# Embedding, feature-map attention, prototype layer, rotary attention and ternary MLP

A Trainium2 kernel in raw Bass, and a series of changes to it. Each change is traced through the code, then its result is given.

The kernel takes 16 tiles of 128 tokens through five stages: E (embedding gathers and their norm), P (feature-map attention), F (prototypes), R (causal rotary attention) and M (an MLP with ternary weights). The stages are skewed by `SKEW`, so step `s.i` works on tile `s.i - SKEW[stage]` of each stage, from step -1 to step 18. Every compute engine runs its own `step` over the same steps, and named semaphores that count by tile order the engines against one another. The eight banks of `PS` are shared by the stages; scores and MLP products both use banks 2 and 3. In the first and last steps, where few stages are active, `idle` issues products of zeros on the tensor queue as filler, into bank 3 or bank 7 by `spare`.

## The inputs

The reference program's inputs, by name, type and shape:

~~~text
x: int32 [16, 128]
mask_BS_i1_0: int32 [16, 128]
itok_BS_0_511: int32 [16, 128]
L0_tok_word_emb: float32 [30522, 256]
L0_tok_pos_emb: float32 [128, 256]
L0_tok_type_emb: float32 [2, 256]
L0_tok_ln_gamma: float32 [256]
L0_tok_ln_beta: float32 [256]
L0_attn_Wq: float32 [256, 256]
L0_attn_bq: float32 [256]
L0_attn_Wk: float32 [256, 256]
L0_attn_bk: float32 [256]
L0_attn_Wv: float32 [256, 256]
L0_attn_bv: float32 [256]
L0_attn_Wo: float32 [256, 256]
L0_attn_bo: float32 [256]
L0_attn_Wfc: float32 [256, 256]
L0_attn_bfc: float32 [256]
L0_attn_proj: float32 [44, 16]
L0_ffn_prototypes: float32 [32, 256]
L0_ffn_B: float32 [32, 16, 256]
L0_ffn_A: float32 [32, 256, 16]
L0_ffn_bias: float32 [32, 256]
L0_ffn_temp: float32 []
L1_attn_Wq: float32 [256, 256]
L1_attn_Wk: float32 [256, 256]
L1_attn_Wv: float32 [256, 256]
L1_attn_Wo: float32 [256, 256]
L1_ffn_W1: float32 [1024, 256]
L1_ffn_b1: float32 [1024]
L1_ffn_W2: float32 [256, 1024]
L1_ffn_b2: float32 [256]
~~~

## The kernel

This version passes the check below. Parts that the changes do not touch are left out, as marked.

~~~python
from contextlib import ExitStack
import numpy as np
import concourse.bass as bass
from concourse import mybir
ALU = mybir.AluOpType
ACT = mybir.ActivationFunctionType
F32 = mybir.dt.float32
F16 = mybir.dt.float16
BF16 = mybir.dt.bfloat16
I32 = mybir.dt.int32
U32 = mybir.dt.uint32
AX_X = mybir.AxisListType.X
P = 128
D = 256
KC = D // P
TILES = 16
H = 16
DH = D // H
M = 44
HP = H // 2
MP = 2 * M
VA = DH + 1
PROTO = 32
RANK = 16
R2 = PROTO * RANK
F1 = 1024
FC = F1 // P
VOCAB, POS, TYPES = 30522, 128, 2
FEATURE_EPS = 1e-4
EMB_EPS, LN_EPS, QUANT_EPS = 1e-12, 1e-5, 1e-5
HIDDEN_SCORE = -1e30
SLOT = 64
PARTS = 3 * DH
KEYS = H * SLOT + DH
SPLIT_W = KEYS + H * SLOT
WS = 256.0
SKEW = {"E": -1, "P": 0, "F": 1, "R": 2, "M": 3}
FIRST_STEP, LAST_STEP = -1, TILES - 1 + SKEW["M"]
LOOP_FROM, LOOP_TO = SKEW["M"] + 1, TILES - 2
class Step:
    def __init__(self, i):
        self.i = i
        self.static = isinstance(i, int)
        self.first = self.static and i == FIRST_STEP
    def has(self, stage):
        return not self.static or 0 <= self.i - SKEW[stage] < TILES
    def tile(self, stage):
        return self.i - SKEW[stage]
    def before(self, stage):
        t = self.i - SKEW[stage]
        return min(max(t, 0), TILES) if self.static else t
    def after(self, stage):
        return self.before(stage) + (1 if self.has(stage) else 0)
    def next_gather(self):
        return not self.static or 0 <= self.i + 2 < TILES
def wait(eng, sem, count):
    if not (isinstance(count, int) and count <= 0):
        eng.wait_ge(sem, count)
def program(nc, A, out):
    with ExitStack() as ctx:
        def sb(name, shape, dt=F32):
            return ctx.enter_context(nc.sbuf_tensor(name, shape, dt))
        def sem(name):
            return ctx.enter_context(nc.semaphore(name))
        PS = ctx.enter_context(nc.psum_tensor("PS", [P, 8, 512], F32))
# ... lines 66 to 83 left out
        ident = sb("ident", [P, P])
        ident_b = sb("ident_b", [P, P], BF16)
        ident_h = sb("ident_h", [P, P], F16)
        idle_w = sb("idle_w", [P, P], F16)
        idle_x = sb("idle_x", [P, 240], F16)
        head_row = sb("head_row", [H, H, P], F16)
        pair_mask = sb("pair_mask", [MP, HP, 2 * VA])
        protoT = sb("protoT", [P, KC, PROTO])
# ... lines 92 to 110 left out
        SPLITS = {"wqkT": (wqkT, 2 * D), "wvT": (wvT, D), "fbT": (fbT, R2), "protoT2": (protoT2, PROTO),
                  "rwqk": (rwqk, 2 * D), "rwv": (rwv, D)}
        whi = {k: sb(f"{k}_hi", [P, KC, n], F16) for k, (_, n) in SPLITS.items()}
        wlo = {k: sb(f"{k}_lo", [P, KC, n], F16) for k, (_, n) in SPLITS.items()}
        w1 = sb("w1", [P, KC * F1])
        w2 = sb("w2", [P, FC * D])
        wneg = sb("wneg", [P, F1])
        w1q = sb("w1q", [P, KC, F1], F16)
        w2q = sb("w2q", [P, FC, D], F16)
        absum = sb("absum", [P, 2])
        thr = sb("thr", [P, 4])
# ... lines 122 to 124 left out
        def slots(o):
            return split[:, 0:2 * H * SLOT].rearrange("p (h s) -> p h s", s=SLOT)[:, :, o:o + DH]
        def h_of(t):
            return hres[:, bass.ds(t, 1), :].rearrange("p a n -> p (a n)")
# ... lines 129 to 133 left out
        LNS = ("E", "P", "F", "R", "M")
# ... lines 135 to 137 left out
        xn = {x: sb(f"xn{x}", [P, D]) for x in "PFRM"}
        xhi = {x: sb(f"xhi{x}", [P, KC, P], F16) for x in "PFRM"}
        xlo = {x: sb(f"xlo{x}", [P, KC, P], F16) for x in "PFRM"}
        qkT = sb("qkT", [P, 4, P])
        sqT = sb("sqT", [P, 4, P])
# ... lines 143 to 177 left out
        rot = sb("rot", [P, 2 * H, DH])
        split = sb("split", [P, SPLIT_W], F16)
        vhi = sb("vhi", [P, H, VA], F16)
        vlo = sb("vlo", [P, H, VA], F16)
        rT = sb("rT", [P, 2 * H // 2, P], F16)
        negmax = sb("negmax", [P, H], F16)
        negmaxT = sb("negmaxT", [H, P], F16)
        phi = sb("phi", [P, 4, 4, P], F16)
        pfull = sb("pfull", [P, 4, 4, P])
        plo = sb("plo", [P, 4, 4, P], F16)
        rden = sb("rden", [P, H])
        rout = sb("rout", [P, D])
        roT = sb("roT", [P, KC, P])
        mh = sb("mh", [P, FC, P])
        mhi = sb("mhi", [P, FC, P], F16)
        mlo = sb("mlo", [P, FC, P], F16)
        hb = sb("hb", [P, D])
        outb = sb("outb", [P, D])
# ... lines 196 to 222 left out
        s2_ps = sem("s2_ps"); phi_ok = sem("phi_ok"); plo_ok = sem("plo_ok"); pv_ps = sem("pv_ps"); ro_ok = sem("ro_ok")
        roT_ps = sem("roT_ps"); roT_ok = sem("roT_ok"); wo_ps = sem("wo_ps"); hR_ok = sem("hR_ok")
        xlo_ok = {x: sem(f"xlo_ok_{x}") for x in "PFRM"}; whi_ok = sem("whi_ok"); wlo_ok = sem("wlo_ok")
        idle_ok = sem("idle_ok"); m_ps = sem("m_ps"); mh_ok = sem("mh_ok"); mlo_ok = sem("mlo_ok"); hb_ok = sem("hb_ok")
        y2_ps = sem("y2_ps"); out_ok = sem("out_ok"); stored = sem("stored")
        N_LOAD = {"E": 2, "P": 8, "F": 5, "R": 5, "M": 4}
        G_CONST, V_CONST = 14, 9
# ... lines 230 to 232 left out
            def get(x, dst, src):
                sp.dma_start(dst, src).then_inc(load[x], 16)
# ... lines 235 to 267 left out
        def _(g):
            def held(sem_, count):
                wait(g, sem_, count)
                g.sem_inc(g_held, 1)
            tables = (A["word"], A["pos"], A["type"])
            def gather(t):
                held(idx_ok, t)
                g.tensor_copy(idx[:, :].unsqueeze(2), ids[:, :, bass.ds(t, 1)]).then_inc(idx_ok, 1)
                held(idx_ok, t + 1)
                for k in range(3):
                    g.indirect_dma_start(emb[:, k, :], None, tables[k],
                                         bass.IndirectOffsetOnAxis(idx[:, k:k + 1], 0)).then_inc(gathered, 16)
# ... lines 280 to 288 left out
            g.wait_ge(g_const, 10)
            g.affine_select(out=ident[:, :], in_=ident[:, :], compare_op=ALU.not_equal, fill=1.0, base=0,
                            pattern=[[-1, P]], channel_multiplier=1).then_inc(g_const, 1)
            g.affine_select(out=half_sq[:, :, :], in_=half_sq[:, :, :], compare_op=ALU.is_ge, fill=0.0, base=0,
                            pattern=[[P, KC], [-DH, H]], channel_multiplier=1).then_inc(g_const, 1)
            g.affine_select(out=mask_f[:, 0, :], in_=mask_f[:, 0, :], compare_op=ALU.is_ge, fill=HIDDEN_SCORE,
                            base=0, pattern=[[-1, P]], channel_multiplier=1).then_inc(g_const, 1)
            g.affine_select(out=mask_f[:, 1, :], in_=mask_f[:, 1, :], compare_op=ALU.is_ge, fill=HIDDEN_SCORE,
# ... lines 297 to 305 left out
            def ln_power(x, t, eps_col):
                wait(g, ln_v[x], 3 * t + 2)
                g.tensor_tensor(rstd[x][:, 0:1], mv[x][:, 1:2], consts[:, eps_col:eps_col + 1], ALU.add)\
                    .then_inc(ln_g[x], 1)
                wait(g, ln_g[x], 2 * t + 1)
                g.tensor_tensor(rstd[x][:, 1:2], rstd[x][:, 0:1], consts[:, 0:1], ALU.pow).then_inc(ln_g[x], 1)
            def step(s):
                if s.has("R"):
                    t = s.tile("R")
                    wait(g, rope_ok, 3 * t + 3)
                    wait(g, rothi_ok, 3 * t)
                    g.tensor_tensor(rot[:, :, :].rearrange("p h d -> p (h d)"), rc[:, :], rs[:, :], ALU.add)\
                        .then_inc(rot_ok, 1)
                if s.has("E"):
                    t = s.tile("E")
                    wait(g, gathered, 48 * t + 48)
                    g.tensor_tensor(esum1[:, :], emb[:, 0, :], emb[:, 1, :], ALU.add).then_inc(e_sum, 1)
                    wait(g, e_sum, 2 * t + 1)
                    g.tensor_tensor(esum[:, :], esum1[:, :], emb[:, 2, :], ALU.add).then_inc(e_sum, 1)
                if s.has("R"):
                    t = s.tile("R")
                    wait(g, rothi_ok, 3 * t + 1)
                    g.tensor_tensor(slots(32), rot[:, :, :], slots(16), ALU.subtract).then_inc(rotlo_ok, 1)
                if s.has("M"):
                    t = s.tile("M")
                    if s.static and t == 0:
                        g.wait_ge(load["M"], 16 * N_LOAD["M"])
                    wait(g, hR_ok, t + 1)
                    wait(g, out_ok, t)
                    g.tensor_tensor(hb[:, :], h_of(t), b2[:, :], ALU.add).then_inc(hb_ok, 1)
                    wait(g, mh_ok, 2 * t + 2)
                    wait(g, y2_ps, t)
                    g.tensor_tensor(mlo[:, :, :], mh[:, :, :], mhi[:, :, :], ALU.subtract).then_inc(mlo_ok, 1)
                if s.has("F"):
                    t = s.tile("F")
                    wait(g, near_ok, t + 1)
                    g.tensor_tensor(dist[:, :], near[:, :], halves[:, :], ALU.pow).then_inc(dist_ok, 1)
                if s.has("E"):
                    t = s.tile("E")
                    ln_power("E", t, 1)
                    wait(g, ln_v["E"], 3 * t + 3)
                    g.tensor_tensor(escaled[:, :], ehat[:, :], gamma[:, :], ALU.mult).then_inc(e_out, 1)
                    wait(g, e_out, 2 * t + 1)
                    g.tensor_tensor(h_of(t), escaled[:, :], beta[:, :], ALU.add).then_inc(e_out, 1)
                if s.has("E"):
                    t = s.tile("E")
                    if s.first:
                        ln_power("P", t, 2)
                    if s.next_gather():
                        gather(t + 1)
                    if not s.first:
                        ln_power("P", t, 2)
                if s.has("F"):
                    ln_power("R", s.tile("F"), 2)
                if s.has("P"):
                    ln_power("F", s.tile("P"), 2)
                if s.has("R"):
                    ln_power("M", s.tile("R"), 2)
# ... lines 364 to 370 left out
        def _(v):
            def held(sem_, count):
                wait(v, sem_, count)
                v.sem_inc(v_held, 1)
            def bc(ap, shape):
                return ap.to_broadcast(shape)
# ... lines 377 to 385 left out
            def norm_sums(x, t, src, sem_, count):
                held(sem_, count)
                v.bn_stats(stats[x][:, :], src).then_inc(ln_v[x], 1)
            def norm_join(x, t):
                held(ln_v[x], 3 * t + 1)
                v.bn_aggr(mv[x][:, :], stats[x][:, :]).then_inc(ln_v[x], 1)
            def norm_stats(x, t, src, sem_, count):
                norm_sums(x, t, src, sem_, count)
                norm_join(x, t)
            def norm_apply(x, t, src, dst):
                wait(v, ln_g[x], 2 * t + 2)
                v.tensor_scalar(dst, src, mv[x][:, 0:1], rstd[x][:, 1:2], ALU.subtract, ALU.mult)\
                    .then_inc(ln_v[x], 1)
            def td(bank):
                return PS[:, bank:bank + 2, 0:8 * M].rearrange("p b (h m) -> p b h m", m=M)
            def heads(tile_):
                return tile_[:, :].rearrange("p (b h m) -> p b h m", b=2, m=M)
            def per_head(ap):
                return bc(ap.rearrange("p (b h) -> p b h", b=2).unsqueeze(3), [P, 2, 8, M])
            def setup_p():
                v.wait_ge(proj_in, 16 * 8)
                v.tensor_scalar(proj[:, :], proj[:, :], 0.5, None, ALU.mult).then_inc(s_const, 1)
                v.memset(va[:, :, :], 1.0).then_inc(s_const, 1)
                v.wait_ge(s_const, 2)
                v.wait_ge(wof_ps, 3)
                v.tensor_copy(wof[:, :, :], PS[:, 4:6, 0:D]).then_inc(wof_ok, 1)
                v.wait_ge(load["P"], 16 * N_LOAD["P"])
                v.tensor_tensor(bof[:, :], PS[:, 6, 0:D], bfc[:, :], ALU.add).then_inc(wof_ok, 1)
                v.wait_ge(wof_ok, 2)
            def split_weights(name, n):
                v.wait_ge(whi_ok, n)
                v.scalar_tensor_tensor(out=wlo[name][:, :, :], in0=SPLITS[name][0][:, :, :], scalar=WS,
                                       in1=whi[name][:, :, :], op0=ALU.mult, op1=ALU.subtract).then_inc(wlo_ok, 1)
# ... lines 419 to 434 left out
                split_weights("fbT", 3)
                split_weights("protoT2", 4)
            def setup_constants():
                v.memset(idle_w[:, :], 0.0).then_inc(idle_ok, 1)
                v.memset(idle_x[:, :], 0.0).then_inc(idle_ok, 1)
                v.memset(split[:, :], 0.0).then_inc(tern_abs, 1)
                v.memset(vhi[:, :, :], 1.0).then_inc(tern_abs, 1)
                v.memset(vlo[:, :, :], 0.0).then_inc(tern_abs, 1)
            def setup_masks():
                v.wait_ge(g_const, 17)
                v.tensor_copy(ident_b[:, :], ident[:, :]).then_inc(tern_abs, 1)
                v.tensor_copy(ident_h[:, :], ident[:, :]).then_inc(tern_abs, 1)
                v.tensor_copy(head_row[:, :, :], bc(ident[0:H, 0:H].unsqueeze(2), [H, H, P])).then_inc(tern_abs, 1)
                v.tensor_copy(mask_qk[:, :, :], bc(mask_f[:, 0:1, :], [P, 4, P])).then_inc(tern_abs, 1)
                v.tensor_copy(mask_kq[:, :, :], bc(mask_f[:, 1:2, :], [P, 4, P])).then_inc(tern_abs, 1)
            def setup_r():
                v.wait_ge(load["R"], 16 * N_LOAD["R"])
                for table in (rope_cos, rope_sin):
                    v.tensor_scalar(table[:, 0:D], table[:, 0:D], 0.25 / WS, None, ALU.mult).then_inc(tern_abs, 1)
                    v.tensor_scalar(table[:, D:], table[:, D:], 1.0 / WS, None, ALU.mult).then_inc(tern_abs, 1)
            def abs_sum(k, w):
                v.wait_ge(load["M"], 16 * N_LOAD["M"])
                v.tensor_reduce(absum[:, k:k + 1], w[:, :], AX_X, ALU.add, apply_absolute_value=True)\
                    .then_inc(tern_abs, 1)
            def thresholds():
                v.wait_ge(tern_ps, 1)
                v.tensor_scalar(thr[:, 0:2], PS[:, 6, 0:2], 1.0 / (D * F1), QUANT_EPS, ALU.mult, ALU.add)\
                    .then_inc(tern, 1)
                v.wait_ge(tern, 1)
                v.tensor_scalar(thr[:, 2:4], thr[:, 0:2], -0.5, None, ALU.mult).then_inc(tern, 1)
                v.wait_ge(tern, 2)
                v.tensor_scalar(thr[:, 0:2], thr[:, 0:2], 0.5, None, ALU.mult).then_inc(tern, 1)
                v.wait_ge(tern, 3)
            def quantise(k, half):
                w, q = ((w1, w1q), (w2, w2q))[k]
                o, n = half * F1, 3 + 4 * k + 2 * half
                v.wait_ge(tern, n)
                v.tensor_scalar(wneg[:, :], w[:, o:o + F1], thr[:, 2 + k:3 + k], None, ALU.is_lt).then_inc(tern, 1)
                v.wait_ge(tern, n + 1)
                v.scalar_tensor_tensor(out=q[:, :, :].rearrange("p c n -> p (c n)")[:, o:o + F1], in0=w[:, o:o + F1],
                                       scalar=thr[:, k:k + 1], in1=wneg[:, :], op0=ALU.is_gt, op1=ALU.subtract)\
                    .then_inc(tern, 1)
            def setup_between(step_, place):
                if step_ == 1:
                    if place == 0:
                        setup_r()
                    elif place == 1:
                        split_weights("rwqk", 5)
                    elif place == 2:
                        split_weights("rwv", 6)
                    else:
                        abs_sum(place - 3, (w1, w2)[place - 3])
                elif step_ == 2 and place != 2:
                    quantise(*{0: (0, 0), 1: (0, 1), 3: (1, 0), 4: (1, 1)}[place])
            def x_lo(x, t, bank):
                wait(v, xT_ok[x], t + 1)
                v.tensor_tensor(xlo[x][:, :, :], PS[:, bank, 0:D].rearrange("p (c n) -> p c n", c=KC),
                                xhi[x][:, :, :], ALU.subtract).then_inc(xlo_ok[x], 1)
            def by_head(ap):
                return ap.rearrange("p (h d) -> p h d", d=DH)
            def step(s):
                if s.has("M"):
                    t = s.tile("M")
                    wait(v, xT_ps["M"], t)
                    norm_apply("M", t, h_of(t), xn["M"][:, :])
                if s.has("P"):
                    t = s.tile("P")
# ... lines 502 to 507 left out
                if s.has("R"):
                    t = s.tile("R")
# ... lines 510 to 512 left out
                if s.has("M"):
                    x_lo("M", s.tile("M"), 1)
# ... lines 515 to 520 left out
                if s.has("F"):
                    x_lo("F", s.tile("F"), 5)
                if s.has("R"):
                    t = s.tile("R")
# ... lines 525 to 528 left out
                if s.has("P"):
                    t = s.tile("P")
# ... lines 531 to 536 left out
                if s.has("P"):
                    t = s.tile("P")
# ... lines 539 to 543 left out
                if s.has("E"):
                    t = s.tile("E")
                    norm_stats("E", t, esum[:, :], e_sum, 2 * t + 2)
                if s.has("P"):
                    t = s.tile("P")
# ... lines 549 to 553 left out
                if s.has("F"):
                    t = s.tile("F")
# ... lines 556 to 559 left out
                if s.has("R"):
                    t = s.tile("R")
# ... lines 562 to 565 left out
                if s.has("F"):
                    t = s.tile("F")
# ... lines 568 to 575 left out
                if s.has("P"):
                    t = s.tile("P")
# ... lines 578 to 582 left out
                if s.has("R"):
                    t = s.tile("R")
                    wait(v, s1_ps, t + 1)
                    wait(v, nmT_ps, t)
                    v.tensor_reduce(negmax[:, :].rearrange("p (c j) -> p j c", j=4),
                                    PS[:, 0:4, :].rearrange("p j (c k) -> p j c k", c=4), AX_X, ALU.max,
                                    negate=True).then_inc(rmax_ok, 1)
                if s.has("E"):
                    t = s.tile("E")
                    norm_apply("E", t, esum[:, :], ehat[:, :])
                if s.has("F"):
                    t = s.tile("F")
# ... lines 595 to 597 left out
                if s.has("P"):
                    t = s.tile("P")
# ... lines 600 to 609 left out
                if s.has("F"):
                    t = s.tile("F")
# ... lines 612 to 628 left out
                if s.has("M"):
                    t = s.tile("M")
                    wait(v, y2_ps, t + 1)
                    wait(v, hb_ok, t + 1)
                    wait(v, stored, 16 * t)
                    v.tensor_tensor(outb[:, :], PS[:, 6, 0:D], hb[:, :], ALU.add).then_inc(out_ok, 1)
                if s.has("E"):
                    t = s.tile("E")
                    norm_stats("P", t, h_of(t), e_out, 2 * t + 2)
                if s.has("F"):
                    t = s.tile("F")
# ... lines 640 to 642 left out
                if s.has("E"):
                    t = s.tile("E")
                    wait(v, xT_ps["P"], t)
                    norm_apply("P", t, h_of(t), xn["P"][:, :])
                if s.has("P"):
                    t = s.tile("P")
# ... lines 649 to 654 left out
                if s.has("R"):
                    t = s.tile("R")
# ... lines 657 to 660 left out
                if s.has("F"):
                    t = s.tile("F")
                    wait(v, hgT_ps, 2 * t + 2)
                    v.tensor_copy(gT[:, :], PS[0:PROTO, 6, 0:P]).then_inc(hgT_ok, 1)
                if s.has("R"):
                    t = s.tile("R")
# ... lines 667 to 670 left out
                if s.has("P"):
                    t = s.tile("P")
# ... lines 673 to 679 left out
                if s.has("F"):
                    t = s.tile("F")
# ... lines 682 to 684 left out
                if s.has("R"):
                    t = s.tile("R")
# ... lines 687 to 693 left out
                if s.has("F"):
                    t = s.tile("F")
                    norm_stats("R", t, h_of(t), hF_ok, t + 1)
                if s.has("F"):
                    t = s.tile("F")
                    wait(v, xT_ps["R"], t)
                    norm_apply("R", t, h_of(t), xn["R"][:, :])
                if s.has("E"):
                    t = s.tile("E")
                    wait(v, v_ps, t)
                    x_lo("P", t, 0)
                if s.has("P"):
                    t = s.tile("P")
# ... lines 707 to 711 left out
                if s.has("F"):
                    t = s.tile("F")
                    wait(v, rv_ps, t)
                    x_lo("R", t, 1)
                if s.has("R"):
                    t = s.tile("R")
                    wait(v, wo_ps, t + 1)
                    v.tensor_tensor(h_of(t), PS[:, 5, 0:D], h_of(t), ALU.add).then_inc(hR_ok, 1)
                if s.has("P"):
                    t = s.tile("P")
                    norm_sums("F", t, h_of(t), hP_ok, 2 * t + 2)
                if s.has("R"):
                    t = s.tile("R")
                    norm_sums("M", t, h_of(t), hR_ok, t + 1)
                if s.has("P"):
                    norm_join("F", s.tile("P"))
                if s.has("R"):
                    norm_join("M", s.tile("R"))
                if s.has("P"):
                    t = s.tile("P")
# ... lines 732 to 752 left out
        def _(a):
            def copy(dst, src, bias=0.0):
                return a.activation(dst, src, ACT.Identity if bias else ACT.Copy, bias=bias)
            def x_hi(x, t, bank, reader):
                wait(a, xT_ps[x], t + 1)
                wait(a, reader, t)
                copy(xhi[x][:, :, :], PS[:, bank, 0:D].rearrange("p (c n) -> p c n", c=KC)).then_inc(xT_ok[x], 1)
            def split_weights(name):
                a.activation(whi[name][:, :, :], SPLITS[name][0][:, :, :], ACT.Copy, scale=WS).then_inc(whi_ok, 1)
            def step(s):
                if s.has("F"):
                    x_hi("F", s.tile("F"), 5, proto_ps)
                if s.has("R"):
                    t = s.tile("R")
# ... lines 767 to 772 left out
                if s.has("M"):
                    x_hi("M", s.tile("M"), 1, m_ps)
                if s.has("P"):
                    t = s.tile("P")
# ... lines 777 to 779 left out
                if s.has("R"):
                    t = s.tile("R")
# ... lines 782 to 787 left out
                if s.has("F"):
                    t = s.tile("F")
# ... lines 790 to 793 left out
                if s.has("M"):
                    t = s.tile("M")
                    wait(a, m_ps, t + 1)
                    wait(a, mlo_ok, t)
                    for m in range(FC):
                        last = a.activation(mh[:, m, :], PS[:, 2 + m // 4, m % 4 * P:(m % 4 + 1) * P], ACT.Relu,
                                            bias=b1[:, m:m + 1])
                    last.then_inc(mh_ok, 1)
                    wait(a, mh_ok, 2 * t + 1)
                    wait(a, y2_ps, t)
                    copy(mhi[:, :, :], mh[:, :, :]).then_inc(mh_ok, 1)
                if s.has("R"):
                    t = s.tile("R")
                    wait(a, rT_ps, t + 1)
                    wait(a, s2_ps, t)
                    copy(rT[:, HP:, :].rearrange("p c n -> p (c n)"), PS[:, 1, :].bitcast(F16)).then_inc(rkT_ok, 1)
                if s.has("P"):
                    t = s.tile("P")
# ... lines 812 to 821 left out
                if s.has("R"):
                    t = s.tile("R")
                    wait(a, nmT_ps, t + 1)
                    wait(a, s2_ps, t)
                    copy(negmaxT[:, :], PS[0:H, 0, 0:P // 2].bitcast(F16)).then_inc(nmT_ok, 1)
                if s.has("F"):
                    t = s.tile("F")
# ... lines 829 to 831 left out
                if s.has("P"):
                    t = s.tile("P")
# ... lines 834 to 836 left out
                if s.has("R"):
                    t = s.tile("R")
# ... lines 839 to 846 left out
                if s.has("P"):
                    t = s.tile("P")
# ... lines 849 to 852 left out
                if s.has("P"):
                    t = s.tile("P")
# ... lines 855 to 857 left out
                if s.has("E"):
                    x_hi("P", s.tile("E"), 0, v_ps)
                if s.has("R"):
                    t = s.tile("R")
# ... lines 862 to 864 left out
                if s.has("F"):
                    x_hi("R", s.tile("F"), 1, rv_ps)
# ... lines 867 to 887 left out
        def _(pe):
            def transpose2(bank, x):
                for c in range(KC):
                    last = pe.transpose(PS[:, bank, c * P:(c + 1) * P], x[:, c * P:(c + 1) * P], ident[:, :])
                return last
            def token_major(dst, x, w):
                for c in range(KC):
                    last = pe.matmul(dst, x[:, c, :], w[:, c, :], start=(c == 0), stop=(c == KC - 1))
                return last
            def split_product(dst, x, w, first=True, last_=True):
                n = 0
                for c in range(KC):
                    for xp, wp in ((xhi, whi), (xhi, wlo), (xlo, whi)):
                        last = pe.matmul(dst, xp[x][:, c, :], wp[w][:, c, :], start=(first and n == 0),
                                         stop=(last_ and n == 3 * KC - 1))
                        n += 1
                return last
            def masks(banks, mask):
                for j in banks:
                    pe.matmul(PS[:, j, :], ident_b[:, :], mask[:, :, :].rearrange("p c k -> p (c k)"),
                              start=True, stop=False, skip_group_check=True)
            def features(bank, c0):
                for c in range(KC):
                    last = pe.matmul(PS[:, bank + c, 0:8 * M], qkT[:, c0 + c, :], proj[:, :], start=True, stop=True)
                return last
            def idle(n, bank=3):
                for _ in range(n):
                    pe.matmul(PS[:, bank, 0:240], idle_w[:, :], idle_x[:, :], start=True, stop=True,
                              skip_group_check=True)
            def step(s):
                E_, P_, F_, R_, M_ = (s.has(x) for x in "EPFRM")
                fill = s.static and (s.i <= 1 or s.i >= 17)
                spare = 3 if s.static and s.i <= 1 else 7
                e, p, f, r, m = (s.tile(x) for x in "EPFRM")
                if P_:
                    if fill:
                        idle(12, spare)
                    wait(pe, xT_ok["P"], p + 1)
                    wait(pe, xlo_ok["P"], p + 1)
                    wait(pe, oT_ok, p)
# ... lines 928 to 953 left out
                    wait(pe, phi_ok, 4 * s.before("R"))
                    transpose2(1, xn["M"]).then_inc(xT_ps["M"], 1)
                if P_:
                    if fill:
                        idle(5, spare)
                    wait(pe, qk_ok, p + 1)
                    split_product(PS[:, 7, 0:D], "P", "wvT").then_inc(v_ps, 1)
                if M_:
                    if s.static:
                        pe.wait_ge(tern, 11)
                    if fill:
                        idle(5, spare)
                    wait(pe, xT_ok["M"], m + 1)
                    wait(pe, xlo_ok["M"], m + 1)
                    wait(pe, phi_ok, 4 * s.before("R"))
                    for j in range(FC):
                        n = 0
                        for part in (xhi, xlo):
                            for c in range(KC):
# ... lines 973 to 975 left out
                                n += 1
                    last.then_inc(m_ps, 1)
                if P_:
                    wait(pe, rope_ok, 3 * s.after("R"))
# ... lines 980 to 987 left out
                    wait(pe, hF_ok, f)
                    split_product(PS[:, 7, :], "F", "fbT").then_inc(fh_ps, 1)
                if P_:
                    if fill:
                        idle(7, spare)
                    wait(pe, kmx_ok, p + 1)
                    wait(pe, hP_ok, 2 * p)
                    pe.transpose(PS[0:H, 6, 0:P], kmx[:, :], ident[:, :]).then_inc(kmxT_ps, 1)
                if R_:
                    if fill:
                        idle(8, spare)
                    wait(pe, rothi_ok, 3 * r + 3)
                    wait(pe, rotlo_ok, r + 1)
                    wait(pe, vlo_ok, r + 1)
                    wait(pe, xT_ok["M"], s.after("M"))
                    wait(pe, xlo_ok["M"], s.after("M"))
                    for base, bank in ((0, 0), (KEYS, 1)):
                        for c in range(HP):
                            last = pe.transpose(PS[:, bank, c * P // 2:(c + 1) * P // 2].bitcast(F16),
                                                split[:, base + c * P:base + (c + 1) * P], ident_h[:, :])
                    last.then_inc(rT_ps, 1)
                if F_:
                    wait(pe, kdiag_ok, 2 * s.after("P"))
                    wait(pe, hgT_ok, 2 * f)
                    split_product(PS[:, 6, 0:PROTO], "F", "protoT2", last_=False)
                    pe.matmul(PS[:, 6, 0:PROTO], ones[0:1, :], p2[0:1, :], start=False, stop=True)\
                        .then_inc(proto_ps, 1)
                if R_:
                    wait(pe, mh_ok, 2 * s.before("M") + (1 if M_ else 0))
                    masks((2, 3), mask_qk)
                if P_:
                    if fill:
                        idle(9, spare)
                    wait(pe, sq_ok, p + 1)
                    wait(pe, kdiag_ok, 2 * p + 2)
                    wait(pe, d2_ok, s.after("F"))
                    for c in range(KC):
                        pe.matmul(PS[:, 6, 0:H], sqT[:, 2 + c, :], half_sq[:, c, :], start=(c == 0), stop=False)
                    pe.matmul(PS[:, 6, 0:H], ones[0:H, :], kdiag[:, :], start=False, stop=True)
                    for c in range(KC):
                        last = pe.matmul(PS[:, 6, H:2 * H], sqT[:, c, :], half_sq[:, c, :],
                                         start=(c == 0), stop=(c == KC - 1))
                    last.then_inc(kb_ps, 1)
                if R_:
                    if fill:
                        idle(7, spare)
                    wait(pe, rqT_ok, r + 1)
                    wait(pe, rkT_ok, r + 1)
                    masks((0, 1), mask_qk)
                    for h in range(H):
                        o = SLOT * (h % 2)
                        last = pe.matmul(PS[:, h % 4, h // 4 * P:(h // 4 + 1) * P], rT[o:o + PARTS, h // 2, :],
                                         rT[o:o + PARTS, HP + h // 2, :], start=False, stop=True,
                                         skip_group_check=True)
                    last.then_inc(s1_ps, 1)
                if M_:
                    wait(pe, mlo_ok, m + 1)
                    wait(pe, kb_ok, s.after("P"))
                    wait(pe, d2_ok, s.after("F"))
                    for part in (mhi, mlo):
                        for j in range(FC):
                            last = pe.matmul(PS[:, 6, 0:D], part[:, j, :], w2q[:, j, :],
                                             start=(part is mhi and j == 0), stop=(part is mlo and j == FC - 1))
                    last.then_inc(y2_ps, 1)
                if P_:
                    if fill:
                        idle(8, spare)
                    wait(pe, kd_ok, p + 1)
                    features(4, 0).then_inc(tdq_ps, 1)
                if R_:
                    if fill:
                        idle(5, spare)
                    wait(pe, rmax_ok, r + 1)
                    pe.transpose(PS[0:H, 0, 0:P // 2].bitcast(F16), negmax[:, :], ident_h[:, :]).then_inc(nmT_ps, 1)
                    for j in (1, 2, 3, 0):
                        if j == 0:
                            wait(pe, nmT_ok, r + 1)
                        masks((j,), mask_kq)
                        for c in range(4):
                            h = 4 * c + j
                            o = SLOT * (h % 2)
                            pe.matmul(PS[:, j, c * P:(c + 1) * P], rT[o:o + PARTS, HP + h // 2, :],
                                      rT[o:o + PARTS, h // 2, :], start=False, stop=False, skip_group_check=True)
                    for h in range(H):
                        last = pe.matmul(PS[:, h % 4, h // 4 * P:(h // 4 + 1) * P], head_row[:, h, :], negmaxT[:, :],
                                         start=False, stop=True, skip_group_check=True)
                    last.then_inc(s2_ps, 1)
                if P_:
                    if fill:
                        idle(20, spare)
                    wait(pe, qe_ok, p + 1)
                    for j in range(HP):
                        last = pe.transpose(PS[0:MP, 4 + j // 4, j % 4 * P:(j % 4 + 1) * P],
# ... lines 1081 to 1085 left out
                        last = pe.transpose(PS[:, 7, c * P:(c + 1) * P], hg[:, c * P:(c + 1) * P], ident[:, :])
                    last.then_inc(hgT_ps, 1)
                if P_:
                    if fill:
                        idle(3, spare)
                    wait(pe, kp_ok, p + 1)
                    wait(pe, v_ok, p + 1)
                    wait(pe, d2_ok, s.after("F"))
# ... lines 1094 to 1096 left out
                    for j in range(HP):
                        last = pe.matmul(PS[0:MP, 6, 2 * VA * j:2 * VA * (j + 1)],
                                         kp[:, j * MP:(j + 1) * MP],
                                         va[:, 2 * j:2 * j + 2, :].rearrange("p h d -> p (h d)"), start=True, stop=True)
                    last.then_inc(ctx_ps, 1)
                if F_:
# ... lines 1103 to 1106 left out
                    wait(pe, out_ok, s.after("M"))
                    pe.transpose(PS[0:PROTO, 6, 0:P], hg[:, R2:], ident[:, :]).then_inc(hgT_ps, 1)
                if P_:
                    if fill:
                        idle(5, spare)
                    wait(pe, qp_ok, p + 1)
                    wait(pe, ctx_ok, p + 1)
                    for j in range(HP):
                        last = pe.matmul(PS[:, 4, 2 * VA * j:2 * VA * (j + 1)], qp[:, j, :], ctxt[:, j, :],
                                         start=True, stop=True)
                    last.then_inc(o_ps, 1)
                if F_:
                    wait(pe, hgT_ok, 2 * f + 2)
                    pe.matmul(PS[:, 7, 0:D], gT[:, :], fbias[:, :], start=False, stop=True).then_inc(y_ps, 1)
                if R_:
                    wait(pe, qp_ok, s.after("P"))
                    wait(pe, vlo_ok, r + 1)
                    for j in range(4):
                        if fill:
                            idle(20 if j == 0 else 6 if j == 2 else 0, spare)
                        wait(pe, plo_ok, 2 * r + 1 + j // 2)
                        for c in range(4):
                            h = 4 * c + j
                            o = PS[:, 5, VA * h:VA * (h + 1)]
                            pe.matmul(o, phi[:, j, c, :], vhi[:, h, :], start=True, stop=False)
                            pe.matmul(o, phi[:, j, c, :], vlo[:, h, :], start=False, stop=False)
                            last = pe.matmul(o, plo[:, j, c, :], vhi[:, h, :], start=False, stop=True)
                    last.then_inc(pv_ps, 1)
                if P_:
                    if fill:
                        idle(7, spare)
                    wait(pe, o_ok, 2 * p + 2)
                    wait(pe, phi_ok, 4 * s.after("R"))
                    wait(pe, xlo_ok["M"], s.after("M"))
                    wait(pe, xlo_ok["R"], s.before("F"))
                    transpose2(1, onorm).then_inc(oT_ps, 1)
                if E_:
                    if s.first:
                        idle(16, spare)
                    wait(pe, ln_v["P"], 3 * e + 3)
                    wait(pe, phi_ok, 4 * s.after("R"))
                    transpose2(0, xn["P"]).then_inc(xT_ps["P"], 1)
                if R_:
                    if fill:
                        idle(5, spare)
                    wait(pe, ro_ok, 2 * r + 2)
                    wait(pe, o_ok, 2 * s.after("P"))
                    transpose2(4, rout).then_inc(roT_ps, 1)
                if P_:
                    if fill:
                        idle(3, spare)
                    wait(pe, oT_ok, p + 1)
                    wait(pe, ctx_ok, p + 1)
                    wait(pe, hgT_ok, 2 * s.after("F"))
# ... lines 1161 to 1163 left out
                    wait(pe, phi_ok, 4 * s.after("R"))
                    transpose2(1, xn["R"]).then_inc(xT_ps["R"], 1)
                if R_:
                    if fill:
                        idle(3, spare)
                    wait(pe, roT_ok, r + 1)
                    wait(pe, ro_ok, 2 * r + 2)
                    token_major(PS[:, 5, 0:D], roT, rwo).then_inc(wo_ps, 1)
            pe.wait_ge(idle_ok, 2)
            idle(50)
            pe.wait_ge(g_const, 17)
            pe.wait_ge(load["P"], 16 * N_LOAD["P"])
            for i in range(KC):
# ... lines 1177 to 1186 left out
            pe.wait_ge(s_const, 2)
            pe.wait_ge(wlo_ok, 2)
            step(Step(0))
            idle(24)
            pe.wait_ge(p2_ok, 2)
            pe.wait_ge(hP_ok, 2)
            for c in range(KC):
                last = pe.matmul(PS[0:1, 6, 0:PROTO], ones[:, 0:1], proto_sq[:, c, :],
                                 start=(c == 0), stop=(c == KC - 1))
            last.then_inc(p2_ps, 1)
            idle(12)
            pe.wait_ge(p2_ok, 8)
            pe.wait_ge(wlo_ok, 4)
            step(Step(1))
# ... lines 1201 to 1203 left out
            pe.wait_ge(wlo_ok, 6)
            pe.matmul(PS[:, 6, 0:2], ones[:, :], absum[:, :], start=True, stop=True).then_inc(tern_ps, 1)
            pe.wait_ge(tern, 1)
            for i in range(2, LOOP_FROM):
# ... lines 1208 to 1212 left out
def rotary_tables():
    inv = (np.float32(1.0) / np.power(np.float32(10000.0), np.arange(0, DH, 2, dtype=np.float32) / np.float32(DH)))
    theta = np.arange(P, dtype=np.float32)[:, None] * inv.astype(np.float32)[None, :]
    cos, sin = np.cos(theta).astype(np.float32), np.sin(theta).astype(np.float32)
    signed = np.stack([-sin, sin], axis=-1).reshape(P, DH)
    return np.tile(np.repeat(cos, 2, axis=-1), (1, 2 * H)), np.tile(signed, (1, 2 * H))
def kernel(**inputs):
# ... lines 1220 to 1222 left out
    def cols(x, n):
        return x.reshape(n, P).T
# ... lines 1225 to 1242 left out
    for name, x in laid.items():
        x = np.ascontiguousarray(x)
        arrays[f"in_{name}"] = x
        aps[name] = nc.dram_tensor(f"in_{name}", x.shape, mybir.dt.from_np(x.dtype), kind="ExternalInput").ap()
    out = nc.dram_tensor("out_0", (TILES, P, D), F32, kind="ExternalOutput").ap()
# ... lines 1248 to 1251 left out
~~~

## The check

Each version is built for the chip and then run in the instruction-level simulator with its race detector on. The run must end, and the outputs must be finite and agree with the reference within bounds. A version can fail by a data race (a PSUM bank conflict among them), a semaphore race, a deadlock, NaN or inf, wrong values, a read of memory that it has not written, or a refusal by the build. The simulator fills memory that was never written with NaN and refuses most reads of bytes that still belong to an earlier tile.

## Change 1, to the kernel above

~~~diff
--- before.py
+++ after.py
@@ -1108,7 +1108,7 @@
                     pe.transpose(PS[0:PROTO, 6, 0:P], hg[:, R2:], ident[:, :]).then_inc(hgT_ps, 1)
                 if P_:
                     if fill:
-                        idle(5, spare)
+                        idle(5)
                     wait(pe, qp_ok, p + 1)
                     wait(pe, ctx_ok, p + 1)
                     for j in range(HP):
@@ -1123,7 +1123,7 @@
                     wait(pe, vlo_ok, r + 1)
                     for j in range(4):
                         if fill:
-                            idle(20 if j == 0 else 6 if j == 2 else 0, spare)
+                            idle(20 if j == 0 else 6 if j == 2 else 0)
                         wait(pe, plo_ok, 2 * r + 1 + j // 2)
                         for c in range(4):
                             h = 4 * c + j
@@ -1134,7 +1134,7 @@
                     last.then_inc(pv_ps, 1)
                 if P_:
                     if fill:
-                        idle(7, spare)
+                        idle(7)
                     wait(pe, o_ok, 2 * p + 2)
                     wait(pe, phi_ok, 4 * s.after("R"))
                     wait(pe, xlo_ok["M"], s.after("M"))
~~~

This change drops the `spare` argument from three filler `idle` calls in the `P_` and `R_` branches around the `o_ps`, `pv_ps` and `oT_ps` work, so they take the default bank 3. Two things are to be checked: whether the two `P_` calls write the same bank as before in every step with `fill`, and whether the scores in `PS` bank 3 have been read before `idle` in the `plo_ok` loop overwrites them.

`P_` holds for `s.i` from 0 to 15, and `fill` for -1, 0, 1, 17 and 18. The two `P_` calls therefore run in steps 0 and 1 only, where `spare` is 3, the default of `bank`. Both keep their bank.

`R_` holds from 2 to 17, so the loop's call runs in step 17 alone, with `r` = 15 and `spare` = 7; it moves to bank 3. Heads 3, 7, 11 and 15 leave their scores there in the matmuls that end with `last.then_inc(s2_ps, 1)`. `P_` and `F_` are off, so PE then meets only `wait(pe, qp_ok, s.after("P"))`, whose count 16 it met in step 15, and `wait(pe, vlo_ok, r + 1)`, passed earlier in this step. Neither counts a read of these scores.

At `j == 0` the 20 fillers issue before any `plo_ok` wait, unordered with the read that makes `phi[:, 3]`. The Trainium skill's page "PSUM — Partial Sum Buffer" calls this a bank collision, and zeros replace columns 0 to 239. The six fillers at `j == 2` also precede count 32, but issue later.

Verdict: it fails with a data race.

Result: the version failed with a data race.

~~~text
PsumBankConflict: PSUM bank conflict (core 0): Activation READ(PS) and the earlier PE WRITE(PS) both use PSUM bank 3, partitions 0-31, and nothing orders them: the earlier instruction is PE instruction #4756 and engine Activation is only synchronized with PE instructions through #4736. Two engines may not access one 2048-byte PSUM bank within the same 32-partition quadrant at the same time, reads included and whether or not their bytes overlap (here partitions 0-127 on PE and 0-127 on Activation): the bank is one single-ported RAM per partition and the hardware does not arbitrate. On trn2 the NEFF runs to completion and NRT reports TRAINIUM_NC_ERROR_TYPE_PSUM_COLLISION (NRT_EXEC_COMPLETED_WITH_ERR, code 1004), a colliding read can return corrupted data and a colliding Activation or DVE write is mostly dropped; measured for every pairing of a PE write, an Activation read or write and a DVE read or write in one block, clean across quadrants and across banks. Order the two with a semaphore wait, or put them on different banks. (neuron-cc's scheduler fences such pairs, in a pass concourse does not run; Tile serializes the accesses to each PSUM bank.)
[cut]
~~~

## Change 2, to the kernel above

~~~diff
--- before.py
+++ after.py
@@ -1056,7 +1056,7 @@
                     features(4, 0).then_inc(tdq_ps, 1)
                 if R_:
                     if fill:
-                        idle(5, spare)
+                        idle(5)
                     wait(pe, rmax_ok, r + 1)
                     pe.transpose(PS[0:H, 0, 0:P // 2].bitcast(F16), negmax[:, :], ident_h[:, :]).then_inc(nmT_ps, 1)
                     for j in (1, 2, 3, 0):
@@ -1074,7 +1074,7 @@
                     last.then_inc(s2_ps, 1)
                 if P_:
                     if fill:
-                        idle(20, spare)
+                        idle(20)
                     wait(pe, qe_ok, p + 1)
                     for j in range(HP):
                         last = pe.transpose(PS[0:MP, 4 + j // 4, j % 4 * P:(j % 4 + 1) * P],
@@ -1087,7 +1087,7 @@
                     last.then_inc(hgT_ps, 1)
                 if P_:
                     if fill:
-                        idle(3, spare)
+                        idle(3)
                     wait(pe, kp_ok, p + 1)
                     wait(pe, v_ok, p + 1)
                     wait(pe, d2_ok, s.after("F"))
~~~

This change makes the `idle` calls before the `rmax_ok`, `qe_ok` and `kp_ok` waits write the default bank 3 instead of bank `spare`. Two things are to be checked: whether the `tensor_reduce` into `negmax` has read `PS` bank 3 before the `idle(5)` ahead of the `rmax_ok` wait writes it, and whether the two `P_` calls keep their bank in every step where `fill` is true.

`R_` and `fill` meet only in step 17, with `r` = 15 and `spare` = 7, so `idle(5)` moves from bank 7 to bank 3. That bank then holds the first scores of heads 3, 7, 11 and 15, complete when `s1_ps` reaches 16. Their reader is the Vector `tensor_reduce` over `PS[:, 0:4, :]`, which starts after `wait(v, s1_ps, t + 1)` and signals `rmax_ok`.

Between `s1_ps` and the filler PE runs only the `M_` branch, into bank 6. Its waits are `mlo_ok` at 15, a GpSimd count of M tile 14, and `kb_ok` and `d2_ok` at 16, counts of P and F tiles from earlier steps. None counts the reduction; `wait(pe, rmax_ok, r + 1)` does, and it stands behind the filler. PE can thus write zeros into columns 0 to 239 of bank 3 while the Vector engine reads the bank: a collision, with head 3 and most of head 7 open to loss before their maximum is taken.

The two `P_` calls run with `fill` only in steps 0 and 1, where `spare` is already 3, so they are unchanged.

Verdict: it fails with a data race.

Result: the version failed with a data race.

~~~text
PsumBankConflict: PSUM bank conflict (core 0): PE WRITE(PS) and the earlier DVE READ(PS) both use PSUM bank 3, partitions 0-31, and nothing orders them: the earlier instruction is DVE instruction #987 and engine PE is only synchronized with DVE instructions through #986. Two engines may not access one 2048-byte PSUM bank within the same 32-partition quadrant at the same time, reads included and whether or not their bytes overlap (here partitions 0-127 on DVE and 0-127 on PE): the bank is one single-ported RAM per partition and the hardware does not arbitrate. On trn2 the NEFF runs to completion and NRT reports TRAINIUM_NC_ERROR_TYPE_PSUM_COLLISION (NRT_EXEC_COMPLETED_WITH_ERR, code 1004), a colliding read can return corrupted data and a colliding Activation or DVE write is mostly dropped; measured for every pairing of a PE write, an Activation read or write and a DVE read or write in one block, clean across quadrants and across banks. Order the two with a semaphore wait, or put them on different banks. (neuron-cc's scheduler fences such pairs, in a pass concourse does not run; Tile serializes the accesses to each PSUM bank.)
[cut]
~~~

## Change 3, to the kernel above

~~~diff
--- before.py
+++ after.py
@@ -954,15 +954,11 @@
                     wait(pe, phi_ok, 4 * s.before("R"))
                     transpose2(1, xn["M"]).then_inc(xT_ps["M"], 1)
                 if P_:
-                    if fill:
-                        idle(5, spare)
                     wait(pe, qk_ok, p + 1)
                     split_product(PS[:, 7, 0:D], "P", "wvT").then_inc(v_ps, 1)
                 if M_:
                     if s.static:
                         pe.wait_ge(tern, 11)
-                    if fill:
-                        idle(5, spare)
                     wait(pe, xT_ok["M"], m + 1)
                     wait(pe, xlo_ok["M"], m + 1)
                     wait(pe, phi_ok, 4 * s.before("R"))
@@ -988,14 +984,10 @@
                     wait(pe, hF_ok, f)
                     split_product(PS[:, 7, :], "F", "fbT").then_inc(fh_ps, 1)
                 if P_:
-                    if fill:
-                        idle(7, spare)
                     wait(pe, kmx_ok, p + 1)
                     wait(pe, hP_ok, 2 * p)
                     pe.transpose(PS[0:H, 6, 0:P], kmx[:, :], ident[:, :]).then_inc(kmxT_ps, 1)
                 if R_:
-                    if fill:
-                        idle(8, spare)
                     wait(pe, rothi_ok, 3 * r + 3)
                     wait(pe, rotlo_ok, r + 1)
                     wait(pe, vlo_ok, r + 1)
~~~

This change deletes the four filler `idle` calls ahead of the waits on `qk_ok`, `xT_ok["M"]`, `kmx_ok` and `rothi_ok`. Two things are to be checked: whether no later matmul or read depends on the data or written bits those calls left in `PS` banks 3 and 7, and whether the remaining semaphore waits order every access without the time the fillers took.

The two `P_` calls run with `fill` in steps 0 and 1 and write bank 3. The `R_` call runs in step 17 and the `M_` call in steps 17 and 18, both into bank 7. Each filler is a product of zeros over 240 columns with `start=True`. The first scores in bank 3 come in step 2, after `masks((2, 3), mask_qk)` has written all 512 columns with `start=True`, so neither data nor written bits from steps 0 and 1 reach them. Bank 7 serves the `P_` and `F_` branches, such as the `start=False` product of `gT`. These end with steps 15 and 16, before the deleted fillers of that bank.

A filler holds no wait and no `then_inc`, so every count stays. Each deleted call stood ahead of waits that stay in its branch: `qk_ok` at `p + 1`; `xT_ok["M"]` and `xlo_ok["M"]` at `m + 1`; `kmx_ok` at `p + 1`; `rothi_ok` at `3 * r + 3`. Work that arrives sooner still stops at those lines. The fillers that remain stay behind `pe.wait_ge(idle_ok, 2)`, which covers both their operands.

Verdict: it passes the check.

Result: the version passed the check.

## Change 4, to the kernel above

~~~diff
--- before.py
+++ after.py
@@ -955,14 +955,14 @@
                     transpose2(1, xn["M"]).then_inc(xT_ps["M"], 1)
                 if P_:
                     if fill:
-                        idle(5, spare)
+                        idle(5)
                     wait(pe, qk_ok, p + 1)
                     split_product(PS[:, 7, 0:D], "P", "wvT").then_inc(v_ps, 1)
                 if M_:
                     if s.static:
                         pe.wait_ge(tern, 11)
                     if fill:
-                        idle(5, spare)
+                        idle(5)
                     wait(pe, xT_ok["M"], m + 1)
                     wait(pe, xlo_ok["M"], m + 1)
                     wait(pe, phi_ok, 4 * s.before("R"))
@@ -989,7 +989,7 @@
                     split_product(PS[:, 7, :], "F", "fbT").then_inc(fh_ps, 1)
                 if P_:
                     if fill:
-                        idle(7, spare)
+                        idle(7)
                     wait(pe, kmx_ok, p + 1)
                     wait(pe, hP_ok, 2 * p)
                     pe.transpose(PS[0:H, 6, 0:P], kmx[:, :], ident[:, :]).then_inc(kmxT_ps, 1)
~~~

This change makes the `idle` calls before the `qk_ok`, `xT_ok["M"]` and `kmx_ok` waits write the default bank 3 instead of bank `spare`. Two things are to be checked: whether the `P_` calls run with `fill` only where `spare` is already 3, and whether every earlier read of `PS` bank 3 is finished when the `M_` call writes it ahead of its own `phi_ok` wait.

`P_` is true for steps 0 to 15 and `fill` for -1, 0, 1, 17 and 18. The calls ahead of `qk_ok` and `kmx_ok` run in steps 0 and 1, where `spare` is 3, so they write the same bank.

`M_` meets `fill` in steps 17 and 18, so its call moves from bank 7 to bank 3. The bank holds the scores of R tile 14 in step 17 and tile 15 in step 18. Earlier in each of those steps PE passes `wait(pe, phi_ok, 4 * s.before("R"))` ahead of `transpose2(1, xn["M"])`, for 60 and 64: all four increments of every R tile so far. The `phi` reads are therefore complete before the filler. The maximum over the first scores ended at `rmax_ok` one step before. The Relu reads of the previous M tile ended before `masks((2, 3), mask_qk)`, which waits for `mh_ok` at 27 in step 16 and 29 in step 17.

The zeros are then replaced by the `M_` products on the same in-order queue, and the Scalar engine reads bank 3 only after `wait(a, m_ps, t + 1)`.

Verdict: it passes the check.

Result: the version passed the check.
